# A change to a kernel

A Trainium2 kernel in Tile for eight cores. Each change is traced through the code before it is run; then its result is given, and at the end why.

## The inputs

From the reference program:

~~~python
kernel_name = 'mk_adaln_ffn_d1_seqx_r8_947eaa'
~~~

The reference program's inputs, by name, type and shape, before any split over the cores:

~~~text
x: bfloat16 [128, 32, 512]
cond_128: bfloat16 [128, 128]
L0_cond_W0: bfloat16 [128, 128]
L0_cond_b0: bfloat16 [128]
L0_cond_W1: bfloat16 [128, 128]
L0_cond_b1: bfloat16 [128]
L0_cond_W2: bfloat16 [128, 8]
L0_cond_b2: bfloat16 [8]
L0_cond_weight: bfloat16 [8, 32, 32, 1]
L0_cond_bias_k: bfloat16 [8, 32]
L0_ffn_W_base: bfloat16 [512, 512]
L0_ffn_b_base: bfloat16 [512]
L0_ffn_A_w: bfloat16 [16, 512]
L0_ffn_B_w: bfloat16 [512, 16]
L0_ffn_router_w: bfloat16 [8, 512]
L0_ffn_cores: bfloat16 [8, 16, 16]
~~~

## The kernel

This version passes the check below.

~~~python
import concourse.bass as bass
from concourse import mybir
from concourse.libnrt import PhysicalAddress, get_dma_mask_from_physical, logical_to_physical_core_id
BF = mybir.dt.bfloat16
F32 = mybir.dt.float32
ALU = mybir.AluOpType
ACTF = mybir.ActivationFunctionType
AX = mybir.AxisListType
PSUM = bass.MemoryType.PSUM
def input_shard_spec():
    return {
        "x": (("core_a", "core_b", "hbm"), None, None),
        "cond_128": (("core_a", "core_b", "hbm"), None),
    }
FIRST = ((1,), (2,), (4,), (5,), (3,), (6, 7))
LATER = ((1,), (4, 5), (2, 3), (6, 7))
GROUPS = (FIRST, LATER, LATER, LATER)
def _phys_of_rank(arm, rank):
    return logical_to_physical_core_id(arm.logical - arm.logical % 8 + rank, arm.node_id_4)
def _incoming(arm, ranks):
    return sum(get_dma_mask_from_physical(_phys_of_rank(arm, r), arm.pa.phys).bit_count() for r in ranks)
def bc(ap, axis, n):
    ap = ap.unsqueeze(axis)
    shape = list(ap.shape)
    shape[axis] = n
    return ap.to_broadcast(shape)
def kernel(tc, ins, outs):
    nc = tc.nc
    V, S, G, T = nc.vector, nc.scalar, nc.gpsimd, nc.tensor
    out = outs[0]
    xv = ins["x"][:, :, :].rearrange("b c h -> (b c) h").rearrange("(t p) h -> p t h", p=128)
    Wv = ins["L0_ffn_W_base"][:, :].rearrange("(c p) d -> p c d", p=128)
    ov = out[:, :, :].rearrange("b c h -> (b c) h").rearrange("(r t p) h -> p r t h", p=128, t=4)
    with (
        tc.sbuf_pool(name="sb", bufs=1) as sb,
        tc.tile_pool(name="pz", bufs=2, space=PSUM) as pz,
        tc.tile_pool(name="ps", bufs=2, space=PSUM) as ps,
        tc.tile_pool(name="py", bufs=1, space=PSUM) as py,
    ):
        def tile(name, shape, dt=BF):
            return sb.tile(shape, dt, name=name)
        every = [[tile(f"every{t}_{g}", [128, len(rs), 512]) for g, rs in enumerate(GROUPS[t])] for t in range(4)]
        mine = [tile(f"mine{t}", [128, 512]) for t in range(4)]
        emb = tile("emb", [16, 128])
        W0, W1 = tile("W0", [128, 128]), tile("W1", [128, 128])
        W2, b2r = tile("W2", [128, 8]), tile("b2r", [128, 8])
        b0, b1 = tile("b0", [128, 1]), tile("b1", [128, 1])
        wn, wbd = tile("wn", [128, 2, 32]), tile("wbd", [128, 2, 4, 32])
        bkp, Bk = tile("bkp", [128, 2]), tile("Bk", [128, 2, 128])
        xs = [tile(f"xs{t}", [128, 512]) for t in range(4)]
        ws = [tile(f"ws{j}", [128, 512]) for j in range(4)]
        ext_n = tile("ext_n", [128, 512])
        BwN, corN = tile("BwN", [128, 4, 128]), tile("corN", [128, 128])
        bbr = tile("bbr", [128, 512])
        ident, mean = tile("ident", [128, 128]), tile("mean", [128, 128])
        mask, fold = tile("mask", [128, 4, 32]), tile("fold", [128, 32])
        erep, rdiag = tile("erep", [128, 2, 4, 32]), tile("rdiag", [128, 16])
        warm = tile("warm", [128, 1], F32)
        h1 = tile("h1", [128, 128])
        WT = tile("WT", [128, 4, 4, 128])
        p_dummy = pz.tile([128, 512], F32, name="p_dummy", tag="za")
        def dummies(n):
            for _ in range(n):
                T.matmul(p_dummy[:, 0:128], lhsT=mean[:], rhs=mean[:], start=True, stop=True)
        with tc.manual_schedule():
            nc.sync.dma_start(out=emb[:], in_=ins["cond_128"][:, :])
            nc.sync.dma_start(out=W0[:], in_=ins["L0_cond_W0"][:, :])
            nc.sync.dma_start(out=b0[:], in_=ins["L0_cond_b0"][:].unsqueeze(1))
            nc.sync.dma_start(out=W1[:], in_=ins["L0_cond_W1"][:, :])
            nc.sync.dma_start(out=b1[:], in_=ins["L0_cond_b1"][:].unsqueeze(1))
            V.memset(ident[:], 0.0)
            V.memset(mean[:], 1.0 / 128)
            V.memset(ext_n[:], 0.0)
            V.memset(BwN[:], 0.0)
            V.memset(corN[:], 0.0)
            G.affine_select(out=ident[:], in_=ident[:], compare_op=ALU.not_equal, fill=1.0, base=0,
                            pattern=[[-1, 128]], channel_multiplier=1)
            G.dma_start(out=W2[:], in_=ins["L0_cond_W2"][:, :])
            G.dma_start(out=b2r[:], in_=ins["L0_cond_b2"][:].partition_broadcast(128))
            G.dma_start(out=wn[:], in_=ins["L0_cond_weight"][:, :, :, :].rearrange(
                "k o i u -> (k o) (i u)").rearrange("(c p) i -> p c i", p=128))
            G.dma_start(out=bkp[:], in_=ins["L0_cond_bias_k"][:, :].rearrange(
                "k o -> (k o)").rearrange("(c p) -> p c", p=128))
            G.dma_start(out=corN[:, 0:16], in_=ins["L0_ffn_cores"][:, :, :].rearrange("e r q -> (e r) q"))
            nc.sync.dma_start(out=BwN[:, :, 0:16], in_=ins["L0_ffn_B_w"][:, :].rearrange("(c p) r -> p c r", p=128))
            nc.sync.dma_start(out=ext_n[0:8, :], in_=ins["L0_ffn_router_w"][:, :])
            nc.sync.dma_start(out=xs[0][:], in_=xv[:, 0, :])
            nc.sync.dma_start(out=ws[0][:], in_=Wv[:, 0, :])
            nc.sync.dma_start(out=ext_n[8:24, :], in_=ins["L0_ffn_A_w"][:, :])
            nc.sync.dma_start(out=ws[1][:], in_=Wv[:, 1, :])
            nc.sync.dma_start(out=ws[2][:], in_=Wv[:, 2, :])
            nc.sync.dma_start(out=ws[3][:], in_=Wv[:, 3, :])
            nc.sync.dma_start(out=bbr[:], in_=ins["L0_ffn_b_base"][:].partition_broadcast(128))
            for t in range(1, 4):
                nc.sync.dma_start(out=xs[t][:], in_=xv[:, t, :])
            S.activation(warm[:], mean[:, 0:1], ACTF.Gelu)
            V.memset(h1[:], 0.0)
            V.memset(erep[:], 0.0)
            V.memset(rdiag[:], 0.0)
            V.memset(mask[:], 0.0)
            for b in range(4):
                V.memset(mask[32 * b : 32 * b + 32, b, :], 1.0)
            with nc.allow_low_precision("sum of a 0/1 row"):
                V.tensor_reduce(fold[:], ident[:].rearrange("p (b i) -> p i b", b=4), axis=AX.X, op=ALU.add)
            dummies(14)
            p = ps.tile([128, 16], BF, name="p_emb", tag="s")
            T.transpose(p[:], emb[:], ident[0:16, 0:16])
            embT = tile("embT", [128, 16])
            V.tensor_copy(embT[:], p[:])
            dummies(2)
            p = ps.tile([128, 16], F32, name="p_h0", tag="s")
            T.matmul(p[:], lhsT=W0[:], rhs=embT[:], start=True, stop=True)
            h0 = tile("h0", [128, 16])
            S.activation(h0[:], p[:], ACTF.Gelu, bias=b0[:])
            dummies(7)
            p = ps.tile([128, 16], F32, name="p_h1", tag="s")
            T.matmul(p[:], lhsT=W1[:], rhs=h0[:], start=True, stop=True)
            S.activation(h1[:, 0:16], p[:], ACTF.Gelu, bias=b1[:])
            dummies(5)
            pl = ps.tile([128, 8], F32, name="p_l", tag="s")
            T.matmul(pl[:], lhsT=h1[:], rhs=W2[:], start=True, stop=False)
            dummies(1)
            BwT, corT, CB = tile("BwT", [128, 512]), tile("corT", [128, 128]), tile("CB", [128, 512])
            pBw = pz.tile([128, 1024], BF, name="p_Bw", tag="za")
            for c in range(4):
                T.transpose(pBw[:, 128 * c : 128 * c + 128], BwN[:, c, :], ident[:])
            T.matmul(pl[:], lhsT=ident[:], rhs=b2r[:], start=False, stop=True)
            nmax, ssum, rs = tile("nmax", [16, 1], F32), tile("ssum", [16, 1], F32), tile("rs", [16, 1], F32)
            e = tile("e", [16, 8], F32)
            V.tensor_reduce(nmax[:], pl[0:16, :], axis=AX.X, op=ALU.max, negate=True)
            S.activation(e[:], pl[0:16, :], ACTF.Exp, bias=nmax[:], accum_out=ssum[:])
            S.activation(erep[0:16].rearrange("p c k i -> p (c k) i"), bc(pl[0:16, :], 2, 32), ACTF.Exp, bias=nmax[:])
            V.tensor_copy(BwT[:], pBw[:, 0:512])
            V.tensor_tensor(wbd[:], bc(wn[:], 2, 4), bc(mask[:], 1, 2), op=ALU.mult)
            V.reciprocal(rs[:], ssum[:])
            def w_transpose(j):
                p = pz.tile([128, 1024], BF, name=f"p_W{j}", tag="zazb"[2 * (j % 2) : 2 * (j % 2) + 2])
                p = p[:, 0:512].rearrange("p (c q) -> p c q", c=4)
                for c in range(4):
                    T.transpose(p[:, c, :], ws[j][:, 128 * c : 128 * c + 128], ident[:])
                return p
            wki, cz, xT = tile("wki", [128, 2, 32]), tile("cz", [128, 2, 24]), tile("xT", [128, 4, 128])
            ex24, ext = tile("ex24", [128, 4, 24]), tile("ext", [128, 4, 136])
            dummies(4)
            pxT = pz.tile([128, 1024], BF, name="p_xT", tag="zb")
            for c in range(4):
                T.transpose(pxT[:, 128 * c : 128 * c + 128], xs[0][:, 128 * c : 128 * c + 128], ident[:])
            dummies(3)
            pw = ps.tile([128, 2, 32], F32, name="p_w", tag="s")
            for c in range(2):
                T.matmul(pw[:, c, :], lhsT=wbd[:, c], rhs=fold[:], start=True, stop=True)
            pex = py.tile([128, 4, 24], BF, name="p_ext", tag="ya")
            for c in range(4):
                T.transpose(pex[:, c, :], ext_n[:, 128 * c : 128 * c + 128], ident[:, 0:24])
            V.tensor_scalar(rdiag[0:16, :], ident[0:16, 0:16], rs[:], None, op0=ALU.mult)
            V.tensor_copy(wki[:], pw[:])
            V.tensor_copy(ex24[:], pex[:])
            pW = pz.tile([128, 1024], BF, name="p_W0", tag="za")[:, 0:512].rearrange("p (c q) -> p c q", c=4)
            patt = py.tile([128, 2, 16], F32, name="p_att", tag="yb")
            for c in range(4):
                if c == 3:
                    for k in range(2):
                        T.matmul(patt[:, k, :], lhsT=erep[:, k], rhs=rdiag[:], start=True, stop=True)
                T.transpose(pW[:, c, :], ws[0][:, 128 * c : 128 * c + 128], ident[:])
            S.copy(xT[:].rearrange("p c q -> p (c q)"), pxT[:, 0:512])
            S.copy(WT[:, 0, :, :], pW)
            pcz = ps.tile([128, 2, 24], F32, name="p_cz", tag="s")
            for c in range(4):
                T.matmul(pcz[:, 0, :], lhsT=mean[:], rhs=ex24[:, c, :], start=(c == 0), stop=(c == 3))
            pW1 = w_transpose(1)
            for c in range(4):
                T.matmul(pcz[:, 1, :], lhsT=xT[:, c, :], rhs=ex24[:, c, :], start=(c == 0), stop=(c == 3))
            G.tensor_copy(Bk[:], bc(bkp[:], 2, 128))
            G.tensor_copy(ext[:, :, 128:136], ex24[:, :, 0:8])
            G.tensor_copy(ext[:, :, 0:128].rearrange("p c (e r) -> p c e r", e=8), bc(ex24[:, :, 8:24], 2, 8))
            L = [tile(f"L{t}", [128, 2, 4, 32]) for t in range(4)]
            AT = [tile(f"AT{t}", [128, 4, 32]) for t in range(4)]
            yT = [tile(f"yT{t}", [128, 4, 128]) for t in range(4)]
            xb = [tile(f"xb{t}", [128, 512]) for t in range(4)]
            st = [dict() for _ in range(4)]
            att = tile("att", [128, 2, 16])
            def build_L(t):
                a = patt if t == 0 else att
                (V if t == 0 else G).tensor_tensor(L[t][:], bc(a[:, :, 4 * t : 4 * t + 4], 3, 32),
                                bc(bc(fold[:], 1, 4), 1, 2), op=ALU.mult)
            cb = [tile(f"cb{t}", [128, 128]) for t in range(4)]
            def agg(ts):
                p = ps.tile([128, len(ts), 32], F32, name=f"p_A{ts[0]}", tag="s") if ts == (0,) else None
                if p is None:
                    p = ps.tile([128, len(ts), 160], F32, name=f"p_A{ts[0]}", tag="s")
                for i, t in enumerate(ts):
                    for c in range(2):
                        T.matmul(p[:, i, 0:32], lhsT=L[t][:, c], rhs=wki[:, c, :], start=(c == 0), stop=(c == 1))
                    if t:
                        for c in range(2):
                            T.matmul(p[:, i, 32:160], lhsT=Bk[:, c, :], rhs=L[t][:, c].rearrange("p b i -> p (b i)"),
                                     start=(c == 0), stop=(c == 1))
                return p
            def mask_A(t, p, i):
                V.tensor_tensor(AT[t][:], bc(p[:, i, 0:32], 1, 4), mask[:], op=ALU.mult)
            def y_alloc(t):
                st[t]["py"] = [py.tile([128, 512], F32, name=f"p_y{t}{h}", tag=f"y{h}") for h in "ab"]
            def y_main(t):
                a = AT[t][:].rearrange("p b o -> p (b o)")
                y_alloc(t)
                for c in range(4):
                    if c == 2:
                        T.matmul(st[t]["py"][1][:, 0:256], lhsT=ident[:], rhs=bc(cb[t][:], 1, 2), start=True, stop=False)
                    T.matmul(st[t]["py"][c // 2][:, 128 * (c % 2) : 128 * (c % 2) + 128],
                             lhsT=xs[t][:, 128 * c : 128 * c + 128], rhs=a, start=(c < 2), stop=(c != 2))
            def y_evac(t):
                pa, pb = st[t]["py"]
                V.tensor_tensor(yT[t][:, 0:2, :], pa[:, 0:256].rearrange("p (c q) -> p c q", c=2),
                                bc(cb[t][:], 1, 2), op=ALU.add)
                S.copy(yT[t][:, 2:4, :], pb[:, 0:256].rearrange("p (c q) -> p c q", c=2))
            def route(t):
                s = st[t]
                s["pe"] = p = ps.tile([128, 136], F32, name=f"p_e{t}", tag="s")
                nm = tile(f"nm{t}", [128, 1], F32)
                sm = tile(f"sm{t}", [128, 1], F32)
                s["rc"], s["sm"], s["ex"] = tile(f"rc{t}", [128, 1], F32), sm, tile(f"ex{t}", [128, 8], F32)
                if t == 0:
                    terms = [(cb[0][:], cz[:, 0, :]), (AT[0][:].rearrange("p b o -> p (b o)"), cz[:, 1, :])]
                    for i, (w, v) in enumerate(terms):
                        T.matmul(p[:, 128:136], lhsT=w, rhs=v[:, 0:8], start=(i == 0), stop=(i == 1))
                    for i, (w, v) in enumerate(terms):
                        T.matmul(p[:, 0:128], lhsT=w, rhs=bc(v[:, 8:24], 1, 8), start=(i == 0), stop=(i == 1))
                else:
                    for c in range(4):
                        T.matmul(p[:], lhsT=yT[t][:, c, :], rhs=ext[:, c, :], start=(c == 0), stop=(c == 3))
                V.tensor_reduce(nm[:], p[:, 128:136], axis=AX.X, op=ALU.max, negate=True)
                S.activation(s["ex"][:], p[:, 128:136], ACTF.Exp, bias=nm[:], accum_out=sm[:])
            def weigh(t):
                s = st[t]
                V.reciprocal(s["rc"][:], s["sm"][:])
                s["Q"] = tile(f"Q{t}", [128, 8, 16])
                V.scalar_tensor_tensor(s["Q"][:], s["pe"][:, 0:128].rearrange("p (e r) -> p e r", e=8), s["rc"][:],
                                       bc(s["ex"][:], 2, 16), op0=ALU.mult, op1=ALU.mult)
            def base_alloc(t, h):
                st[t]["pm", h] = pz.tile([128, 512], F32, name=f"p_m{t}{h}", tag=("za", "zb")[t % 2])
            def base(t, h, cs=range(4)):
                for c in cs:
                    T.matmul(st[t]["pm", h][:, 0:256], lhsT=yT[t][:, c, :], rhs=WT[:, 2 * h : 2 * h + 2, c, :],
                             start=(c == 0), stop=False)
            def residual(t):
                T.matmul(st[t]["pm", 1][:, 0:256], lhsT=ident[:], rhs=xb[t][:, 256:512], start=False, stop=False)
            def turn(t):
                s = st[t]
                pP = ps.tile([128, 128], BF, name=f"p_p{t}", tag="s")
                T.transpose(pP[:], s["Q"][:].rearrange("p e r -> p (e r)"), ident[:])
                s["P"] = tile(f"P{t}", [128, 128])
                V.tensor_copy(s["P"][:], pP[:])
            def finish(t):
                s = st[t]
                for h in range(2):
                    T.matmul(s["pm", h][:, 0:256], lhsT=s["P"][:], rhs=CB[:, 256 * h : 256 * h + 256], start=False, stop=True)
                V.tensor_tensor(mine[t][:, 0:256], s["pm", 0][:, 0:256], xb[t][:, 0:256], op=ALU.add)
                S.copy(mine[t][:, 256:512], s["pm", 1][:, 0:256])
            def add_base(eng, t):
                eng.tensor_tensor(xb[t][:], xs[t][:], bbr[:], op=ALU.add)
            build_L(0)
            V.tensor_copy(att[:], patt[:])
            V.tensor_copy(cz[:], pcz[:])
            pcor = pz.tile([128, 1024], BF, name="p_cor", tag="za")
            T.transpose(pcor[:, 0:128], corN[:], ident[:])
            pc = py.tile([128, 128], F32, name="p_c0", tag="ya")
            for c in range(2):
                T.matmul(pc[:], lhsT=Bk[:, c, :], rhs=L[0][:, c].rearrange("p b i -> p (b i)"), start=(c == 0), stop=(c == 1))
            pA = agg((0,))
            mask_A(0, pA, 0)
            S.copy(cb[0][:], pc[:])
            S.copy(WT[:, 1, :, :], pW1)
            build_L(1)
            add_base(G, 0)
            build_L(2)
            build_L(3)
            V.tensor_copy(corT[:], pcor[:, 0:128])
            pW2 = w_transpose(2)
            V.tensor_copy(WT[:, 2, :, :], pW2)
            pW3 = w_transpose(3)
            S.copy(WT[:, 3, 0:2, :], pW3[:, 0:2, :])
            route(0)
            y_main(0)
            y_evac(0)
            pCB = pz.tile([128, 512], F32, name="p_CB", tag="zb")
            T.matmul(pCB[:], lhsT=corT[:], rhs=BwT[:], start=True, stop=True)
            weigh(0)
            pA = agg((1,))
            base_alloc(0, 0)
            base_alloc(0, 1)
            base(0, 0, (0, 1))
            base(0, 1, (0, 1))
            S.copy(WT[:, 3, 2:4, :], pW3[:, 2:4, :])
            mask_A(1, pA, 0)
            S.mul(CB[:], pCB[:], 2.0)
            S.copy(cb[1][:], pA[:, 0, 32:160])
            turn(0)
            base(0, 0, (2, 3))
            base(0, 1, (2, 3))
            residual(0)
            add_base(V, 1)
            finish(0)
            y_main(1)
            y_evac(1)
            pA = agg((2, 3))
            route(1)
            for i in range(2):
                mask_A(2 + i, pA, i)
            for i in range(2):
                S.copy(cb[2 + i][:], pA[:, i, 32:160])
            weigh(1)
            add_base(V, 2)
            for t in range(1, 4):
                base_alloc(t, 0)
                base_alloc(t, 1)
                base(t, 0)
                base(t, 1)
                residual(t)
                turn(t)
                if t < 3:
                    y_main(t + 1)
                if t < 3:
                    y_evac(t + 1)
                finish(t)
                if t < 3:
                    route(t + 1)
                    weigh(t + 1)
                    if t == 1:
                        add_base(V, 3)
        shared = [v[:] for row in every for v in row]
        with tc.collective(replica_groups=[list(range(8))], shared_outs=shared, sems=len(shared)) as cc:
            sems, it = [], iter(cc.sems)
            for t in range(4):
                sems.append([next(it) for _ in GROUPS[t]])
            for arm in tc.SwitchCoreId([mybir.EngineType.Pool, mybir.EngineType.SP], n=512):
                rank = arm.logical % 8
                if rank == 0:
                    cc.wait_entry_barrier(synchronizes=shared)
                    order = [(t, g) for t in range(4) for g in (-1, *range(len(GROUPS[t])))]
                    i = order.index((1, -1))
                    order[i - 1], order[i] = order[i], order[i - 1]
                    for t, g in order:
                        if g < 0:
                            nc.sync.dma_start(out=ov[:, 0, t, :], in_=mine[t][:])
                        else:
                            ranks = GROUPS[t][g]
                            cc.wait_inc(sems[t][g], _incoming(arm, ranks), acquire=[every[t][g][:]])
                            nc.sync.dma_start(out=ov[:, ranks[0] : ranks[-1] + 1, t, :], in_=every[t][g][:])
                else:
                    phys = _phys_of_rank(arm, 0)
                    dst = PhysicalAddress.from_phys(phys)
                    for t in range(4):
                        g = [rank in ranks for ranks in GROUPS[t]].index(True)
                        cc.remote_dma(every[t][g][:, rank - GROUPS[t][g][0], :], mine[t][:], remote_sem=sems[t][g],
                                      pid=dst.pnc, routing_id=dst.rid,
                                      dma_engine_mask=get_dma_mask_from_physical(arm.pa.phys, phys))
~~~

## The check

Each version is built for the chip and then run in the instruction-level simulator with its race detector on. The run must end, and the outputs must be finite and agree with the reference within bounds. A version can fail by a data race, a semaphore race, a deadlock, NaN or inf, wrong values, a read of memory that it has not written, or a refusal by the build. The simulator fills memory that was never written with NaN and refuses most reads of bytes that still belong to an earlier tile. Tile gives a tile its slot at its first write; tiles of one tag take their slots in the order in which the code first writes them, while other ready work may be reordered; a deadlock over slots is found when the kernel is built.

## Change 1, to the kernel above

~~~diff
--- before.py
+++ after.py
@@ -123,8 +123,9 @@
             BwT, corT, CB = tile("BwT", [128, 512]), tile("corT", [128, 128]), tile("CB", [128, 512])
             pBw = pz.tile([128, 1024], BF, name="p_Bw", tag="za")
             for c in range(4):
+                if c == 2:
+                    T.matmul(pl[:], lhsT=ident[:], rhs=b2r[:], start=False, stop=True)
                 T.transpose(pBw[:, 128 * c : 128 * c + 128], BwN[:, c, :], ident[:])
-            T.matmul(pl[:], lhsT=ident[:], rhs=b2r[:], start=False, stop=True)
             nmax, ssum, rs = tile("nmax", [16, 1], F32), tile("ssum", [16, 1], F32), tile("rs", [16, 1], F32)
             e = tile("e", [16, 8], F32)
             V.tensor_reduce(nmax[:], pl[0:16, :], axis=AX.X, op=ALU.max, negate=True)
@@ -167,9 +168,12 @@
             pcz = ps.tile([128, 2, 24], F32, name="p_cz", tag="s")
             for c in range(4):
                 T.matmul(pcz[:, 0, :], lhsT=mean[:], rhs=ex24[:, c, :], start=(c == 0), stop=(c == 3))
-            pW1 = w_transpose(1)
-            for c in range(4):
-                T.matmul(pcz[:, 1, :], lhsT=xT[:, c, :], rhs=ex24[:, c, :], start=(c == 0), stop=(c == 3))
+            pW1 = pz.tile([128, 1024], BF, name="p_W1", tag="zb")[:, 0:512].rearrange("p (c q) -> p c q", c=4)
+            for c in range(4):
+                if c == 1:
+                    for k in range(4):
+                        T.matmul(pcz[:, 1, :], lhsT=xT[:, k, :], rhs=ex24[:, k, :], start=(k == 0), stop=(k == 3))
+                T.transpose(pW1[:, c, :], ws[1][:, 128 * c : 128 * c + 128], ident[:])
             G.tensor_copy(Bk[:], bc(bkp[:], 2, 128))
             G.tensor_copy(ext[:, :, 128:136], ex24[:, :, 0:8])
             G.tensor_copy(ext[:, :, 0:128].rearrange("p c (e r) -> p c e r", e=8), bc(ex24[:, :, 8:24], 2, 8))
@@ -216,26 +220,29 @@
             def route(t):
                 s = st[t]
                 s["pe"] = p = ps.tile([128, 136], F32, name=f"p_e{t}", tag="s")
+                a = AT[t][:].rearrange("p b o -> p (b o)")
                 nm = tile(f"nm{t}", [128, 1], F32)
                 sm = tile(f"sm{t}", [128, 1], F32)
                 s["rc"], s["sm"], s["ex"] = tile(f"rc{t}", [128, 1], F32), sm, tile(f"ex{t}", [128, 8], F32)
                 if t == 0:
-                    terms = [(cb[0][:], cz[:, 0, :]), (AT[0][:].rearrange("p b o -> p (b o)"), cz[:, 1, :])]
+                    terms = [(cb[0][:], cz[:, 0, :]), (a, cz[:, 1, :])]
                     for i, (w, v) in enumerate(terms):
                         T.matmul(p[:, 128:136], lhsT=w, rhs=v[:, 0:8], start=(i == 0), stop=(i == 1))
                     for i, (w, v) in enumerate(terms):
-                        T.matmul(p[:, 0:128], lhsT=w, rhs=bc(v[:, 8:24], 1, 8), start=(i == 0), stop=(i == 1))
+                        T.matmul(p[:, 0:128], lhsT=bc(v[:, 8:24], 1, 8), rhs=w, start=(i == 0), stop=(i == 1))
                 else:
                     for c in range(4):
-                        T.matmul(p[:], lhsT=yT[t][:, c, :], rhs=ext[:, c, :], start=(c == 0), stop=(c == 3))
+                        T.matmul(p[:, 128:136], lhsT=yT[t][:, c, :], rhs=ext[:, c, 128:136], start=(c == 0), stop=(c == 3))
+                    for c in range(4):
+                        T.matmul(p[:, 0:128], lhsT=ext[:, c, 0:128], rhs=yT[t][:, c, :], start=(c == 0), stop=(c == 3))
                 V.tensor_reduce(nm[:], p[:, 128:136], axis=AX.X, op=ALU.max, negate=True)
                 S.activation(s["ex"][:], p[:, 128:136], ACTF.Exp, bias=nm[:], accum_out=sm[:])
             def weigh(t):
                 s = st[t]
                 V.reciprocal(s["rc"][:], s["sm"][:])
-                s["Q"] = tile(f"Q{t}", [128, 8, 16])
-                V.scalar_tensor_tensor(s["Q"][:], s["pe"][:, 0:128].rearrange("p (e r) -> p e r", e=8), s["rc"][:],
-                                       bc(s["ex"][:], 2, 16), op0=ALU.mult, op1=ALU.mult)
+                s["pr"], s["pS"] = tile(f"pr{t}", [128, 8]), tile(f"pS{t}", [128, 128], F32)
+                V.tensor_scalar(s["pr"][:], s["ex"][:], s["rc"][:], None, op0=ALU.mult)
+                S.copy(s["pS"][:], s["pe"][:, 0:128])
             def base_alloc(t, h):
                 st[t]["pm", h] = pz.tile([128, 512], F32, name=f"p_m{t}{h}", tag=("za", "zb")[t % 2])
             def base(t, h, cs=range(4)):
@@ -246,10 +253,10 @@
                 T.matmul(st[t]["pm", 1][:, 0:256], lhsT=ident[:], rhs=xb[t][:, 256:512], start=False, stop=False)
             def turn(t):
                 s = st[t]
-                pP = ps.tile([128, 128], BF, name=f"p_p{t}", tag="s")
-                T.transpose(pP[:], s["Q"][:].rearrange("p e r -> p (e r)"), ident[:])
+                pP = ps.tile([128, 128], F32, name=f"p_p{t}", tag="s")
+                T.matmul(pP[:], lhsT=bc(s["pr"][:], 2, 16), rhs=ident[:], start=True, stop=True)
                 s["P"] = tile(f"P{t}", [128, 128])
-                V.tensor_copy(s["P"][:], pP[:])
+                V.tensor_tensor(s["P"][:], s["pS"][:], pP[:], op=ALU.mult)
             def finish(t):
                 s = st[t]
                 for h in range(2):
@@ -261,14 +268,14 @@
             build_L(0)
             V.tensor_copy(att[:], patt[:])
             V.tensor_copy(cz[:], pcz[:])
-            pcor = pz.tile([128, 1024], BF, name="p_cor", tag="za")
-            T.transpose(pcor[:, 0:128], corN[:], ident[:])
+            pA = agg((0,))
+            mask_A(0, pA, 0)
             pc = py.tile([128, 128], F32, name="p_c0", tag="ya")
             for c in range(2):
                 T.matmul(pc[:], lhsT=Bk[:, c, :], rhs=L[0][:, c].rearrange("p b i -> p (b i)"), start=(c == 0), stop=(c == 1))
-            pA = agg((0,))
-            mask_A(0, pA, 0)
             S.copy(cb[0][:], pc[:])
+            pcor = pz.tile([128, 1024], BF, name="p_cor", tag="za")
+            T.transpose(pcor[:, 0:128], corN[:], ident[:])
             S.copy(WT[:, 1, :, :], pW1)
             build_L(1)
             add_base(G, 0)
~~~

### Trace

1. The diff, hunk by hunk.
 - Hunk 1: the `b2r` matmul that closes `pl` moves between the second and third transposes into `pBw` (tags `s`, `za`).
 - Hunk 2: `w_transpose(1)` is written out; the four matmuls into `pcz[:, 1, :]` move between its first and second transposes (tags `zb`, `s`).
 - Hunk 3, `route`: columns 0:128 of `p` are computed with operands swapped; for t>0 one group of 136 columns becomes two groups.
 - Hunk 3, `weigh`: `Q` goes; `pr` [128,8] bf16 and `pS` [128,128] fp32 come, the latter by a ScalarE copy.
 - Hunk 4, `turn`: the transpose of `Q` becomes a matmul of broadcast `pr` with `ident`, then a VectorE product with `pS`.
 - Hunk 5: `agg((0,))`, `mask_A` move ahead of `pc`; `pcor` moves behind `cb[0]`.

2. Hunk 1. `pl` opens with `start=True` and gets its second matmul with `start=False, stop=True`. Do the two transposes between them clear its bits? The PSUM page of the Trainium skill says that `first_mm` clears the whole bank that it targets. `pBw` is [128,1024] bf16, 2 KiB, a full bank of pool `pz`; `pl` is in pool `ps`. They are different banks, so the bits of `pl` survive. `pBw` slices 0 to 3 are all still written before `V.tensor_copy(BwT[:], pBw[:, 0:512])`. Closed.

3. Hunk 2. The helper for j=1 took `"zazb"[2:4]`, which is `"zb"`; the inline tile also has `zb` and the same view. Its first write is still after `p_xT` and before `p_W3`. The order is transpose c=0, four matmuls k=0..3, transposes c=1,2,3. `xT` is written by `S.copy` above, `ex24` by VectorE above; neither needs `pW1`. The group in `pcz[:, 1, :]` begins after `pcz[:, 0, :]` has stopped, and clearing bits leaves the first group's data. `pW1` and `pcz` are in different banks. Closed.

4. Does the swapped product have the right meaning? For t=0, `w` is [128, 128 tokens] and `v[:, 8:24]` is [128,16]. `bc(...,1,8)` gives [128,8,16], steps 0 and 1, 128 columns in order e*16+r. A matmul gives lhsT.T @ rhs, so row e*16+r, column n holds the sum of v[k,r]*w[k,n]: the former value at [n, e*16+r], transposed. Both terms accumulate with i=0 starting and i=1 stopping. For t=1, 2, 3, `ext[:, c, 0:128]` is laid out `(e r)` with e=8, so the same transposed rows come out over c=0..3.

5. Do the logits survive the second `start=True` in that bank? The group in columns 128:136 stops before columns 0:128 start, for every t. Only bits are cleared, and no later matmul touches 128:136. `V.tensor_reduce` and the `Exp` read stored data. The output is 512+32=544 bytes, inside one 2 KiB bank. All 128 partitions of both ranges are written, so no unwritten value is read.

6. `weigh`. `ex` is written by the `Exp`, `rc` by `V.reciprocal`, both before `V.tensor_scalar(s["pr"]...)`. `rc` is a [128,1] fp32 operand in SBUF. `S.copy(s["pS"][:], s["pe"][:, 0:128])` reads PSUM on ScalarE, which may do so, and writes SBUF. The normalisation by `rc` must not be applied to `pS`, since its partitions are now (e,r) and not tokens; it is indeed applied only to `pr`, whose partitions are tokens.

7. `turn`. lhsT is `bc(pr, 2, 16)`, [128,8,16] with steps 1 and 0: column e*16+r is `pr[:, e]`. With `ident` as rhs the result at [e*16+r, n] is pr[n,e]. Times `pS[e*16+r, n]` this is rc[n]*ex[n,e]*pe[n,e,r], the transposed old `Q`. `P` stays [128 (e r), 128 tokens], which `finish` uses as lhsT against `CB` rows in (e r). The fp32 `pP` is a legal matmul output, and the product has one PSUM input only, `pP`; `pS` is in SBUF. VectorE's limit of one PSUM tensor input is kept.

8. Is a stationary operand with a zero step legal? Existing lhsT operands such as `erep[:, k]` have three dimensions but are contiguous, so the non-mergeable pattern is new. The SBUF page of the Trainium skill gives an operand one start address and step/count pairs up to 4-D, with partitions from dim 0; [128,8,16] fits, and dim 0 steps one row. The TensorE page allows column steps from -1,023 to 1,024 for fast weight load, which includes 0. 128 columns and bf16 on both sides fit. No printed rule refuses it; a builder's own check is the remaining doubt.

9. Slots of tag `s` (2). First writes run p_w, p_cz, p_A0, p_e0, p_A1, p_p0, p_A2, p_e1, p_p1, p_e2, p_p2, p_e3, p_p3. p_A0 needs p_w, read by `wki`. p_p0 needs p_e0, whose last readers are now the `Exp` and the `pS` copy in `weigh(0)`, issued before `turn(0)`. p_A2 needs p_A1, read by `mask_A(1)` and the `cb[1]` copy, both earlier. p_p1 needs p_A2, read by the four operations before `weigh(1)`. p_e2 needs p_e1, released in `weigh(1)`; p_p3 needs p_p2, released in `turn(2)`. Every release precedes its taker in program order, so no cycle.

10. Hunk 5. `za` order stays p_Bw, p_W0, p_cor, p_W2, p_m00, p_m01; p_cor needs an earlier tile done (`p_Bw`, read by `BwT`). `corN` is loaded by DMA. `corT` is copied after `pcor` is transposed. `ya` stays p_ext, p_c0, p_y0a, with `ex24` and `cb[0]` as the reads that release. `pA` needs `L[0]` and `wki`, both earlier on VectorE, whose next operation `mask_A(0)` needs only `pA`; the `cb[0]` copy needs only `pc`. `route(0)` still comes after `AT[0]` and `cb[0]`. No wait turns back.

11. Precision: `pr` is rounded to bf16 and then `P` is, where before `Q` alone was. The logits and softmax stay fp32, and `pS` is fp32, so the extra error is one bf16 rounding of a probability. SBUF grows by about 1 KiB per partition. The collective block is untouched, so its semaphores and counts stand.

12. Weighing. Indices, layouts, PSUM groups and slots all close. The riskiest new access is `lhsT=bc(s["pr"][:], 2, 16)`, closed by its 128 columns in legal step/count form and by `pr` being written in full by `V.tensor_scalar`. The forecast is a pass, with a build refusal of the broadcast weights as the main residual risk.

Verdict before the run: it passes the check (chance of passing: 86 in 100).

### Result

The version was refused by the build.

~~~text
AssertionError: matmul: the stationary operand (lhsT) lowers to [[48, 128], [0, 8], [1, 16]], which must be a [K, M] pattern with exactly one free dimension (got 3 dims including the partition dim); slice or rearrange lhsT so its free dims merge (the compiler back end: "RHS AP can only have one free dimension")
~~~

## Trying a fix

The build refuses a stationary operand whose free dims do not merge. In `[[48, 128], [0, 8], [1, 16]]`, 48 is the row of `cz`, [128, 2, 24]; 0 and 8 are the repeat and 1 and 16 the ranks of `bc(v[:, 8:24], 1, 8)`. So the new line in `route(0)` with `lhsT=bc(v[:, 8:24], 1, 8)` set it off; the same pattern was accepted before as `rhs`. The order `(e r)` needs step 0 outside step 1, which no single step expresses. `turn` makes the same slip: `bc(s["pr"][:], 2, 16)` gives steps 1 and 0. Step 8 judged that operand legal and omitted this one. A repair that keeps both operands stationary, each in one matmul of 128 columns, has to supply 128 stored columns to each. Expanding on VectorE where the values are produced keeps the swapped products; swapping operands back would undo them.

~~~diff
--- before.py
+++ after.py
@@ -230,5 +230,5 @@
                         T.matmul(p[:, 128:136], lhsT=w, rhs=v[:, 0:8], start=(i == 0), stop=(i == 1))
                     for i, (w, v) in enumerate(terms):
-                        T.matmul(p[:, 0:128], lhsT=bc(v[:, 8:24], 1, 8), rhs=w, start=(i == 0), stop=(i == 1))
+                        T.matmul(p[:, 0:128], lhsT=czr[:, i].rearrange("p e r -> p (e r)"), rhs=w, start=(i == 0), stop=(i == 1))
                 else:
                     for c in range(4):
@@ -241,6 +241,6 @@
                 s = st[t]
                 V.reciprocal(s["rc"][:], s["sm"][:])
-                s["pr"], s["pS"] = tile(f"pr{t}", [128, 8]), tile(f"pS{t}", [128, 128], F32)
-                V.tensor_scalar(s["pr"][:], s["ex"][:], s["rc"][:], None, op0=ALU.mult)
+                s["pr"], s["pS"] = tile(f"pr{t}", [128, 8, 16]), tile(f"pS{t}", [128, 128], F32)
+                V.tensor_scalar(s["pr"][:], bc(s["ex"][:], 2, 16), s["rc"][:], None, op0=ALU.mult)
                 S.copy(s["pS"][:], s["pe"][:, 0:128])
             def base_alloc(t, h):
@@ -255,5 +255,5 @@
                 s = st[t]
                 pP = ps.tile([128, 128], F32, name=f"p_p{t}", tag="s")
-                T.matmul(pP[:], lhsT=bc(s["pr"][:], 2, 16), rhs=ident[:], start=True, stop=True)
+                T.matmul(pP[:], lhsT=s["pr"][:].rearrange("p e r -> p (e r)"), rhs=ident[:], start=True, stop=True)
                 s["P"] = tile(f"P{t}", [128, 128])
                 V.tensor_tensor(s["P"][:], s["pS"][:], pP[:], op=ALU.mult)
@@ -269,4 +269,6 @@
             V.tensor_copy(att[:], patt[:])
             V.tensor_copy(cz[:], pcz[:])
+            czr = tile("czr", [128, 2, 8, 16])
+            V.tensor_copy(czr[:], bc(cz[:, :, 8:24], 2, 8))
             pA = agg((0,))
             mask_A(0, pA, 0)
~~~

`czr[:, i]` and `pr` are each 128 contiguous bf16 columns in `(e r)` order, so both stationary operands merge to one free dimension. `ext[:, c, 0:128]` already does. The new tiles cost 512 bytes and about 1 KiB more per partition in SBUF, and no PSUM slot. The copy to `czr` reads `cz` after its write and precedes `route(0)`. Broadcast inputs on VectorE already occur. The remaining risk is a fault that the refusal hid, and slots and layouts recount cleanly. Chance of passing: 91 in 100.

The patched version passed the check.

The run confirms that both stationary operands now build and that the outputs agree with the reference; the patched version was not run on a chip. The patch cures the fault and keeps the swapped products. It gives up the small `pr` of [128, 8] and adds one VectorE copy, from `cz` into `czr`. Its two expansions were run together, so neither is proven alone.

## Why change 1 failed

The deciding rule comes from the message: a stationary operand must lower to a [K, M] pattern with exactly one free dimension. Before the change the broadcast of `cz` was `rhs`, and the stationary operand beside it was `cb[0]` or the rearranged `AT[0]`, each one contiguous run. In `turn` a `T.transpose` read the stored tile `Q`, whose 128 columns are one contiguous run. The build stopped at the operand in `route(0)`, so the refusal of the one in `turn` follows from the rule and was not run.

On a chip. The build refuses this version, so no program exists and nothing reaches a chip.

The trace in hindsight. Step 8 is where it went wrong: "[128,8,16] fits, and dim 0 steps one row". It applied the SBUF page's general 4-D operand form to a stationary operand, and stretched the TensorE page's column-step range for fast weight load into permission for a second free dimension. That range concerns one step between columns.

Step 8 did contrast the contiguous `erep[:, k]` with a "non-mergeable pattern", but it let the shape `[128,8,16]` settle the question. Step 4 wrote out "steps 0 and 1" for the `cz` operand and tested the arithmetic alone, so the pattern that the build refused stood in the trace without a check that its free dimensions merge.

The printed code held a clue: `bc(cb[t][:], 1, 2)` and the earlier `bc(v[:, 8:24], 1, 8)` occur as `rhs`, while the existing `lhsT` slices such as `wbd[:, c]` merge to one run. Step 12 did name broadcast weights as the main residual risk, but it called `lhsT=bc(s["pr"][:], 2, 16)` closed by its "legal step/count form" and did not name the `cz` operand. The arithmetic of steps 4 and 7 holds: the patched version keeps those products and passes with stored columns in the same order.

To carry over. When a change swaps matmul operands or makes a broadcast view stationary, write the new `lhsT` as step/count pairs and check that its free dimensions merge into one. A view accepted as `rhs` does not show that it is accepted as `lhsT`.
